# A change to a kernel

A Trainium2 kernel in Tile for eight cores. Each change is traced through the code before it is run; then its result is given, and at the end why.

## The inputs

From the reference program:

~~~python
kernel_name = 'mk_audio_tower_d1_tok_audfeat256_r4_fd2af5'
~~~

The reference program's inputs, by name, type and shape, before any split over the cores:

~~~text
x: bfloat16 [32, 750, 64]
L0_tok_w: bfloat16 [5, 1, 64]
L0_tok_b: bfloat16 [64]
L0_tok_gamma: bfloat16 [64]
L0_tok_beta: bfloat16 [64]
L0_tok_alpha: bfloat16 [64]
L0_attn_f_in_w: bfloat16 [256, 64]
L0_attn_f_conv_w: bfloat16 [128, 4]
L0_attn_f_conv_b: bfloat16 [128]
L0_attn_f_xproj_w: bfloat16 [48, 128]
L0_attn_f_dt_w: bfloat16 [128, 16]
L0_attn_f_dt_b: bfloat16 [128]
L0_attn_f_A_log: bfloat16 [128, 16]
L0_attn_f_D: bfloat16 [128]
L0_attn_f_out_w: bfloat16 [64, 128]
L0_attn_b_in_w: bfloat16 [256, 64]
L0_attn_b_conv_w: bfloat16 [128, 4]
L0_attn_b_conv_b: bfloat16 [128]
L0_attn_b_xproj_w: bfloat16 [48, 128]
L0_attn_b_dt_w: bfloat16 [128, 16]
L0_attn_b_dt_b: bfloat16 [128]
L0_attn_b_A_log: bfloat16 [128, 16]
L0_attn_b_D: bfloat16 [128]
L0_attn_b_out_w: bfloat16 [64, 128]
L0_ffn_gate_w: bfloat16 [64, 8]
L0_ffn_gate_b: bfloat16 [8]
L0_ffn_W1: bfloat16 [8, 64, 128]
L0_ffn_b1: bfloat16 [8, 128]
L0_ffn_W2: bfloat16 [8, 128, 64]
L0_ffn_b2: bfloat16 [8, 64]
~~~

## The kernel

This version passes the check below.

~~~python
import itertools
import concourse.bass as bass
import concourse.tile as tile
from concourse import mybir
from concourse.replica_groups import get_cc_xor_peer_info
BF = mybir.dt.bfloat16
F32 = mybir.dt.float32
ACT = mybir.ActivationFunctionType
ALU = mybir.AluOpType
PSUM = bass.MemoryType.PSUM
DRAM = bass.MemoryType.DRAM
T = 375
K = 188
TP = 2 * K
R = 192
NB = 4
NG = 4
NS = 16
E = 8
P4 = 94
def input_shard_spec():
    return {"x": (("core_a", "core_b", "hbm"), None, None)}
def kernel(tc, ins, outs):
    nc = tc.nc
    out = outs[0]
    with tc.tile_pool(name="cst", bufs=1) as cst, \
            tc.tile_pool(name="wk", bufs=2) as wk, \
            tc.tile_pool(name="it", bufs=2) as it, \
            tc.tile_pool(name="dr", bufs=1, space=DRAM) as dr, \
            tc.tile_pool(name="pg", bufs=3, space=PSUM) as pg, \
            tc.tile_pool(name="pb", bufs=3, space=PSUM) as pb, \
            tc.tile_pool(name="py", bufs=2, space=PSUM) as py:
        Kern(nc, tc, ins, out, cst, wk, it, dr, pg, pb, py).run()
def flat(ap):
    n = len(ap.shape)
    names = " ".join("abcdefg"[: n - 1])
    return ap.rearrange("p %s -> p (%s)" % (names, names)) if n > 2 else ap
class Kern:
    def __init__(self, nc, tc, ins, out, cst, wk, it, dr, pg, pb, py):
        self.__dict__.update(locals())
    def gps(self, shape, dt=F32):
        return self.pg.tile(shape, dt, name="g", tag="g")
    def exp_table(self):
        self.nc.scalar.preload_act_table_set("natural_log_exp_and_others")
    def setup(self):
        nc, cst, ins = self.nc, self.cst, self.ins
        V = nc.vector
        self.xr = [cst.tile([125, 2, 6 * 64], BF, name="xr%d" % i) for i in range(2)]
        def load_x(eng, i):
            eng.dma_start(self.xr[i][:],
                          ins["x"][2 * i:2 * i + 2, :, :].rearrange("b (p j) c -> p b (j c)", j=6))
        def row(ap):
            return ap.rearrange("(o c) -> o c", o=1)
        idf = cst.tile([128, 128], F32, name="idf")
        nc.gpsimd.memset(idf[:], 0.0)
        nc.gpsimd.affine_select(out=idf[:], in_=idf[:], compare_op=ALU.not_equal, fill=1.0, base=0,
                                pattern=[[-1, 128]], channel_multiplier=1)
        load_x(nc.sync, 0)
        self.prow = cst.tile([9, 64], BF, name="prow")
        nc.scalar.dma_start(self.prow[0:5, :], ins["L0_tok_w"][:, 0, :])
        for r, nm in enumerate(("b", "gamma", "beta", "alpha")):
            (nc.scalar if r % 2 else nc.sync).dma_start(self.prow[5 + r:6 + r, :], row(ins["L0_tok_" + nm][:]))
        self.inw, self.cw, self.al, self.xp, self.dtw, self.ow, self.vrow = {}, {}, {}, {}, {}, {}, {}
        for d in ("f", "b"):
            pre = "L0_attn_%s_" % d
            e1, e2 = (nc.sync, nc.gpsimd) if d == "f" else (nc.sync, nc.sync)
            self.inw[d] = cst.tile([128, 2, 64], BF, name="inw" + d)
            self.cw[d] = cst.tile([128, 4], BF, name="cw" + d)
            self.xp[d] = cst.tile([48, 128], BF, name="xp" + d)
            self.dtw[d] = cst.tile([128, 16], BF, name="dtw" + d)
            self.vrow[d] = cst.tile([3, 128], BF, name="vrow" + d)
            self.al[d] = cst.tile([128, 16], BF, name="al" + d)
            self.ow[d] = cst.tile([64, 128], BF, name="ow" + d)
            e1.dma_start(self.inw[d][:], ins[pre + "in_w"][:, :].rearrange("(s p) c -> p s c", p=128))
            e2.dma_start(self.cw[d][:], ins[pre + "conv_w"][:, :])
            for r, nm in enumerate(("conv_b", "dt_b", "D")):
                (e1 if r == 1 else e2).dma_start(self.vrow[d][r:r + 1, :], row(ins[pre + nm][:]))
            e1.dma_start(self.xp[d][:], ins[pre + "xproj_w"][:, :])
            e2.dma_start(self.dtw[d][:], ins[pre + "dt_w"][:, :])
            e2.dma_start(self.al[d][:], ins[pre + "A_log"][:, :])
            e1.dma_start(self.ow[d][:], ins[pre + "out_w"][:, :])
            if d == "f":
                load_x(nc.sync, 1)
        self.w1 = cst.tile([128, E, 128], BF, name="w1")
        self.gw = cst.tile([128, 2, E], BF, name="gw")
        V.memset(self.gw[:], 0.0)
        for s in range(2):
            nc.sync.dma_start(self.w1[64 * s:64 * s + 64, :, :], ins["L0_ffn_W1"][:, :, :].rearrange("e c h -> c e h"))
            nc.sync.dma_start(self.gw[64 * s:64 * s + 64, s, :], ins["L0_ffn_gate_w"][:, :])
        self.b1 = cst.tile([E, 128], BF, name="b1")
        nc.sync.dma_start(self.b1[:], ins["L0_ffn_b1"][:, :])
        self.w2 = cst.tile([128, E, 64], BF, name="w2")
        nc.sync.dma_start(self.w2[:], ins["L0_ffn_W2"][:, :, :].rearrange("e h c -> h e c"))
        self.b2 = cst.tile([64, 2, 256], BF, name="b2")
        nc.gpsimd.memset(self.b2[:], 0.0)
        for i in range(4):
            for b in range(2):
                r = (2 * i + b) * E
                nc.sync.dma_start(self.b2[r:r + E, b, 64 * i:64 * i + 64], ins["L0_ffn_b2"][:, :])
        self.gb = cst.tile([P4, E], BF, name="gb")
        nc.sync.dma_start(self.gb[:], ins["L0_ffn_gate_b"][:].partition_broadcast(P4))
        self.bof = cst.tile([128, 128], F32, name="bof")
        V.memset(self.bof[:], 0.0)
        V.memset(self.bof[0:64, 0:64], -1.0 / 64)
        V.memset(self.bof[64:128, 64:128], -1.0 / 64)
        self.ones = cst.tile([128, TP], BF, name="ones")
        V.memset(self.ones[:], 1.0)
        self.zero = cst.tile([128, 256], BF, name="zero")
        V.memset(self.zero[:], 0.0)
        self.eps3 = cst.tile([128, 1], F32, name="eps3")
        V.memset(self.eps3[:], 1e-3)
        self.eps5 = cst.tile([128, 1], F32, name="eps5")
        V.memset(self.eps5[:], 1e-5)
        self.exp_table()
        self.xT = [cst.tile([128, 756], BF, name="xT%d" % i) for i in range(2)]
        self.h = [cst.tile([128, TP], BF, name="h%d" % i) for i in range(2)]
        self.xn = [cst.tile([128, 384], BF, name="xn%d" % i) for i in range(2)]
        for i in range(2):
            V.memset(self.xT[i][:, 0:1], 0.0)
            V.memset(self.xT[i][:, 751:756], 0.0)
            V.memset(self.h[i][:, T:TP], 0.0)
            V.memset(self.xn[i][:, 0:3], 0.0)
            V.memset(self.xn[i][:, 3 + TP:], 0.0)
        self.idb = cst.tile([128, 128], BF, name="idb")
        V.tensor_copy(self.idb[:], idf[:])
        self.junk = self.pb.tile([128, TP], F32, name="junk", tag="pbt")
        self.warm(11)
        self.blk = {0: self.gather(0)}
        pp = self.gps([128, 16])
        prow2 = cst.tile([9, 2, 64], BF, name="prow2")
        V.tensor_copy(prow2[:], self.prow[:].rearrange("r (o c) -> r o c", o=1).broadcast_to([9, 2, 64]))
        nc.tensor.matmul(pp[:, 0:9], flat(prow2[:]), self.idb[0:9, 0:9], start=True, stop=True)
        self.pc = cst.tile([128, 9], F32, name="pc")
        V.tensor_copy(self.pc[:], pp[:, 0:9])
        self.dg = cst.tile([128, 6, 128], BF, name="dg")
        for k in range(6):
            V.tensor_scalar_mul(self.dg[:, k, :], self.idb[:], self.pc[:, k:k + 1])
        self.oma = cst.tile([128, 1], F32, name="oma")
        self.bob = cst.tile([128, 128], BF, name="bob")
        self.cen = cst.tile([128, 128], BF, name="cen")
        self.idf = idf
    def setup_g(self):
        V = self.nc.vector
        V.tensor_scalar(self.oma[:], self.pc[:, 8:9], -1.0, 1.0, ALU.mult, ALU.add)
        yield
        V.tensor_scalar_mul(self.bob[:], self.bof[:], -1.0)
        yield
        V.tensor_add(self.cen[:], self.idf[:], self.bof[:])
        yield
    def buffers(self):
        cst, G = self.cst, self.nc.gpsimd
        self.dtu = [cst.tile([128, 2, 2, R], BF, name="dtu%d" % i) for i in range(4)]
        self.stg = [cst.tile([16, 5 * 2 * R], BF, name="stg%d" % i) for i in range(2)]
        self.apair = [cst.tile([128, NG, 2, R], F32, name="apair%d" % i) for i in range(3)]
        self.afl = [cst.tile([128, NG, 2, 2, R], BF, name="afl%d" % i) for i in range(3)]
        self.hs = [cst.tile([128, NG * 2 * R + 4], BF, name="hs%d" % i) for i in range(2)]
        for t in self.stg:
            G.memset(t[:], 0.0)
        for t in self.dtu + self.apair + self.afl:
            G.memset(t[:][..., 0:2], 0.0)
            G.memset(t[:][..., 2 + K:], 0.0)
        for t in self.hs:
            G.memset(t[:, 0:4], 0.0)
            G.memset(t[:, NG * 2 * R:], 0.0)
    def warm(self, n):
        for _ in range(n):
            self.nc.tensor.matmul(self.junk[:], self.zero[:, 0:128], self.ones[:, 0:TP], start=True, stop=True)
    def wps(self, shape, dt=F32):
        return self.py.tile(shape, dt, name="wps", tag="y")
    def weights_g(self, d):
        nc, cst = self.nc, self.cst
        W = self.W[d] = {}
        cwf = cst.tile([128, 4], F32, name="cwf" + d)
        nc.vector.tensor_copy(cwf[:], self.cw[d][:])
        A = W["A"] = cst.tile([128, 16], F32, name="A" + d)
        nc.scalar.activation(A[:], self.al[d][:], ACT.Exp)
        wt = cst.tile([128, 5, 2, 64], BF, name="wt" + d)
        for j in range(4):
            nc.vector.tensor_scalar_mul(
                wt[:, j, :, :], self.inw[d][:, 0:1, :].broadcast_to([128, 2, 64]), cwf[:, j:j + 1])
            yield
        nc.vector.tensor_copy(wt[:, 4, :, :], self.inw[d][:, 1:2, :].broadcast_to([128, 2, 64]))
        ps = self.wps([128, 5, 128], BF)
        for j in range(5):
            nc.tensor.transpose(ps[:, j, :], flat(wt[:, j, :, :]), self.idb[:])
        ps2 = W["ps2"] = self.wps([128, 512], BF)
        nc.tensor.transpose(ps2[:, 0:48], self.xp[d][:], self.idb[0:48, 0:48])
        nc.tensor.transpose(ps2[0:16, 128:256], self.dtw[d][:], self.idb[:])
        nc.tensor.transpose(ps2[:, 384:387], self.vrow[d][:], self.idb[0:3, 0:3])
        yield
        nc.vector.tensor_scalar_mul(A[:], A[:], -1.0)
        yield
        dtT = cst.tile([16, 128], BF, name="dtT" + d)
        nc.vector.tensor_copy(dtT[:], ps2[0:16, 128:256])
        ps3 = self.wps([128, 128])
        nc.tensor.matmul(ps3[:], self.xp[d][0:16, :], dtT[:], start=True, stop=True)
        yield
        wT = W["wT"] = cst.tile([128, 5, 128], BF, name="wT" + d)
        nc.vector.tensor_copy(wT[:], ps[:])
        yield
        vc = W["vc"] = cst.tile([128, 3], F32, name="vc" + d)
        nc.vector.tensor_copy(vc[:], ps2[:, 384:387])
        W["cb"], W["db"] = vc[:, 0:1], vc[:, 1:2]
        xpT = W["xpT"] = cst.tile([128, 48], BF, name="xpT" + d)
        nc.vector.tensor_copy(xpT[:], ps2[:, 0:48])
        yield
        wd = W["wd"] = cst.tile([128, 128], BF, name="wd" + d)
        nc.vector.tensor_copy(wd[:], ps3[:])
        yield
    def late_weights_g(self):
        nc, cst = self.nc, self.cst
        for d in "fb":
            W = self.W[d]
            dd = W["dd"] = cst.tile([128, 128], BF, name="dd" + d)
            nc.vector.tensor_scalar_mul(dd[:], self.idb[:], W["vc"][:, 2:3])
            yield
        for d in "fb":
            W = self.W[d]
            ps = self.gps([128, 64], BF)
            nc.tensor.transpose(ps[:], self.ow[d][:], self.idb[0:64, 0:64])
            ps3 = self.gps([128, 64])
            nc.tensor.matmul(ps3[:], self.ow[d][:], self.cen[0:64, 0:64], start=True, stop=True)
            cow = cst.tile([128, 3, 64], BF, name="cow" + d)
            nc.gpsimd.memset(cow[:], 0.0)
            W["cow"] = flat(cow[:])
            yield 2
            owT = W["owT"] = cst.tile([128, 64], BF, name="owT" + d)
            nc.vector.tensor_scalar_mul(owT[:], ps[:], 0.5)
            nc.vector.tensor_scalar_mul(cow[:, 1, :], ps3[:], 0.5)
            yield
        pb1 = self.gps([128, E], BF)
        nc.tensor.transpose(pb1[:], self.b1[:], self.idb[0:E, 0:E])
        yield 2
        self.b1c = cst.tile([128, E], F32, name="b1c")
        nc.vector.tensor_copy(self.b1c[:], pb1[:])
    def gather(self, bp):
        blk = self.wk.tile([125, 6, 2, 64], BF, name="blk", bufs=1)
        self.nc.vector.tensor_copy(blk[:], self.xr[bp][:].rearrange("p b (j c) -> p j b c", j=6))
        return blk
    def front_g(self, bp):
        nc, wk = self.nc, self.wk
        xT, h, xn = self.xT[bp], self.h[bp], self.xn[bp]
        xTv = xT[:, 1:751].rearrange("c (p j) -> c j p", j=6)
        blk = self.blk.pop(bp, None)
        if blk is None:
            blk = self.gather(bp)
            yield
        pts = []
        for g in range(2):
            ps = self.gps([128, 3, 128])
            for j in range(3):
                nc.tensor.matmul(ps[:, j, 0:125], flat(blk[:, 3 * g + j, :, :]), self.idb[0:125, 0:125],
                                 start=True, stop=True)
            pts.append(ps)
        yield 2
        nc.scalar.activation(xTv[:, 3:6, :], pts[1][:, :, 0:125], ACT.Copy)
        nc.vector.tensor_copy(xTv[:, 0:3, :], pts[0][:, :, 0:125])
        yield 2
        pc = self.gps([128, TP])
        for k in range(5):
            rhs = xT[:, k:k + 752].rearrange("c (k q two) -> c q k two", q=2, two=2)[:, :, :, 0]
            nc.tensor.matmul(pc[:].rearrange("c (q k) -> c q k", q=2), self.dg[:, k, :], rhs,
                             start=(k == 0), stop=False)
        nc.tensor.matmul(pc[:], self.dg[:, 5, :], self.ones[:], start=False, stop=True)
        yield 3
        st = wk.tile([128, 6], F32, name="st")
        nc.vector.bn_stats(st[:], pc[:, 0:T])
        mv = wk.tile([128, 4], F32, name="mv")
        nc.vector.bn_aggr(mv[:, 0:2], st[:])
        yield
        nc.vector.scalar_tensor_tensor(mv[:, 1:2], mv[:, 0:1], mv[:, 0:1], mv[:, 1:2], ALU.mult, ALU.add)
        pm = self.gps([128, 4])
        nc.tensor.matmul(pm[:, 0:2], self.bof[:], mv[:, 0:2], start=True, stop=True)
        yield 2
        gm = wk.tile([128, 10], F32, name="gm")
        nc.vector.tensor_copy(gm[:, 0:2], pm[:, 0:2])
        nc.vector.scalar_tensor_tensor(gm[:, 3:4], gm[:, 0:1], gm[:, 0:1], gm[:, 1:2], ALU.mult, ALU.add)
        nc.scalar.activation(gm[:, 4:5], gm[:, 3:4], ACT.Ln, bias=self.eps3[:], scale=-1.0)
        nc.scalar.activation(gm[:, 5:6], gm[:, 4:5], ACT.Exp, scale=-0.5)
        yield 2
        nc.vector.tensor_mul(gm[:, 6:7], gm[:, 5:6], self.pc[:, 6:7])
        nc.vector.scalar_tensor_tensor(gm[:, 7:8], gm[:, 0:1], gm[:, 6:7], self.pc[:, 7:8], ALU.mult, ALU.add)
        rl = wk.tile([128, TP], F32, name="rl", tag="rl", bufs=1)
        nc.scalar.activation(rl[:, 0:T], pc[:, 0:T], ACT.Relu, bias=gm[:, 7:8], scale=gm[:, 6:7])
        nc.vector.tensor_scalar_mul(gm[:, 8:10], gm[:, 6:8], self.pc[:, 8:9])
        a1 = wk.tile([128, TP], F32, name="a1", tag="a1", bufs=1)
        nc.vector.tensor_scalar(a1[:, 0:T], pc[:, 0:T], gm[:, 8:9], gm[:, 9:10], ALU.mult, ALU.add)
        yield 2
        nc.vector.scalar_tensor_tensor(h[:, 0:T], rl[:, 0:T], self.oma[:], a1[:, 0:T], ALU.mult, ALU.add)
        ph = self.gps([128, TP])
        nc.tensor.matmul(ph[:], self.cen[:], h[:], start=True, stop=True)
        rs = self.rstd(ph)
        yield 4
        nc.vector.tensor_mul(xn[:, 3:3 + TP].rearrange("c (k q) -> c q k", q=2),
                             ph[:].rearrange("c (q k) -> c q k", q=2),
                             rs[:].rearrange("c (q k) -> c q k", q=2))
        yield
    def rstd(self, ph):
        nc, wk = self.nc, self.wk
        sq = wk.tile([128, TP], BF, name="sq", bufs=1)
        nc.scalar.activation(sq[:], ph[:], ACT.Square)
        pq = self.gps([128, TP])
        if self.k < 0:
            self.warm(1)
        nc.tensor.matmul(pq[:], self.bob[:], sq[:], start=True, stop=True)
        lv = wk.tile([128, TP], F32, name="lv", tag="rl", bufs=1)
        nc.scalar.activation(lv[:], pq[:], ACT.Ln, bias=self.eps5[:])
        rs = wk.tile([128, TP], F32, name="rs", tag="a1", bufs=1)
        nc.scalar.activation(rs[:], lv[:], ACT.Exp, scale=-0.5)
        return rs
    def mov(self, u, b, off):
        v = self.xn[u["bp"]][64 * b:64 * b + 64, off:off + TP]
        return v.rearrange("c (k q) -> c q k", q=2)
    def proj_u(self, u, b):
        nc, w = self.nc, u["w"]
        if b == 0:
            u["U"] = self.wk.tile([128, 2, TP], BF, name="U", bufs=3)
        hb = slice(64 * b, 64 * b + 64)
        pu = self.gps([128, 2, K])
        for j in range(4):
            off = j if u["fwd"] else 6 - j
            nc.tensor.matmul(pu[:], w["wT"][hb, j, :], self.mov(u, b, off), start=(j == 0), stop=(j == 3))
        nc.scalar.activation(u["U"][:, b, :], flat(pu[:]), ACT.Silu, bias=w["cb"])
    def proj_z(self, u, b):
        nc, w = self.nc, u["w"]
        if b == 0:
            u["Z"] = self.cst.tile([128, 2, TP], BF, name="Z%d" % u["u"])
        hb = slice(64 * b, 64 * b + 64)
        pz = self.gps([128, 2, K])
        nc.tensor.matmul(pz[:], w["wT"][hb, 4, :], self.mov(u, b, 3), start=True, stop=True)
        nc.scalar.activation(u["Z"][:, b, :], flat(pz[:]), ACT.Silu)
    def delta(self, u, b):
        nc, cst, w, U, fwd = self.nc, self.cst, u["w"], u["U"], u["fwd"]
        if b == 0:
            u["dl"] = self.wk.tile([128, 2, 2, K], F32, name="dl", bufs=3)
        pd = self.gps([128, TP])
        nc.tensor.matmul(pd[:], w["wd"][:], U[:, b, :], start=True, stop=True)
        src = pd[:].rearrange("c (q k) -> c q k", q=2)
        if not fwd:
            src = src[:, ::-1, :]
        nc.scalar.activation(u["dl"][:, :, b, :], src, ACT.Softplus, bias=w["db"])
    def bc_rows(self, u, x, b, alloc=None):
        nc, w, U, fwd = self.nc, u["w"], u["U"], u["fwd"]
        stg = self.stg[u["u"] % 2]
        p = (alloc or self.gps)([16, 2, K])
        nc.tensor.matmul(flat(p[:]), w["xpT"][:, 16 + 16 * x:32 + 16 * x], U[:, b, :], start=True, stop=True)
        o = x * 4 * R + b * R + 2
        pitch = 2 * R + (0 if x == 0 else (1 if fwd else -1))
        dst = stg[:, o:o + 2 * pitch].rearrange("n (s f) -> n s f", s=2)[:, :, 0:K]
        return lambda: nc.vector.tensor_copy(dst, p[:] if fwd else p[:, ::-1, :])
    def bc_store(self, u, x):
        if x == 0:
            u["sc"] = self.dr.tile([2, NS, 4 * R], BF, name="sc%d" % u["u"])
        self.nc.sync.dma_start(u["sc"][x], self.stg[u["u"] % 2][:, x * 4 * R:(x + 1) * 4 * R])
        u["stored", x] = True
        for k in u.get(("wanted", x), ()):
            self.load(k, x)
    def side_engine(self, u):
        return self.nc.gpsimd if u["u"] else self.nc.vector
    def gate_sum(self, u):
        dl = u["dl"]
        u["dp"] = self.wk.tile([128, 2, K], F32, name="dp", bufs=3)
        self.side_engine(u).tensor_add(u["dp"][:], dl[:, 0, :, :], dl[:, 1, :, :])
    def gate_mul(self, u, b):
        nc, dl, U, fwd = self.nc, u["dl"], u["U"], u["fwd"]
        dtu = u["dtu"] = self.dtu[u["u"]]
        uv = U[:, b, :].rearrange("c (q k) -> c q k", q=2)
        if not fwd:
            uv = uv[:, ::-1, :]
        eng = self.side_engine(u)
        eng.tensor_mul(dtu[:, :, b, 2:2 + K], dl[:, :, b, :], uv)
        if not fwd:
            eng.memset(dtu[:, 0, b, 2 + K - 1:2 + K], 0.0)
    def gate_cb(self, u):
        stg = self.stg[u["u"] % 2]
        v = stg[:, 0:8 * R].rearrange("n (x s b r) -> n x s b r", x=2, s=2, b=2)
        u["CB"] = self.wk.tile([16, 2, K], BF, name="CB", bufs=2)
        self.side_engine(u).tensor_mul(u["CB"][:], v[:, 0, 0, :, 2:2 + K], v[:, 1, 0, :, 2:2 + K])
    def prep_g(self, units, zs):
        while self.tick % 8 != 1:
            yield
        self.hold = True
        jobs = [(self.proj_u, u, b) for u in units for b in range(2)]
        jobs += [(self.proj_z, u, b) for u in zs for b in range(2)]
        yield from self.paced(jobs, 2)
        yield from self.paced([(self.delta, u, b) for u in units for b in range(2)], 1)
        self.exp_table()
        self.hold = False
        for u in units:
            yield from self.rows_g(u)
    def rows_g(self, u):
        for x in range(2):
            cps = [self.bc_rows(u, x, b) for b in range(2)]
            if x == 0:
                self.gate_sum(u)
                self.gate_mul(u, 0)
            else:
                self.gate_mul(u, 1)
            yield 3
            for c in cps:
                c()
                yield
            self.bc_store(u, x)
        self.gate_cb(u)
        yield
    @staticmethod
    def paced(jobs, lead):
        for i, (f, *a) in enumerate(jobs):
            f(*a)
            if i == 1:
                yield lead
            elif i % 2:
                yield
    def open_unit(self, u, b):
        nc, w, U = self.nc, u["w"], u["U"]
        pcb = self.gps([128, K])
        nc.tensor.matmul(pcb[:], self.ones[0:16, 0:128], u["CB"][:, b, :], start=True, stop=True)
        y = self.py.tile([128, 2, K], F32, name="y", tag="y")
        uv = U[:, b, :].rearrange("c (q k) -> c q k", q=2)
        if not u["fwd"]:
            uv = uv[:, ::-1, :]
        nc.tensor.matmul(y[:], w["dd"][:], uv, start=True, stop=False)
        u.setdefault("y", []).append(y)
        def own():
            cd = self.wk.tile([128, K], BF, name="cd")
            nc.vector.tensor_mul(cd[:], pcb[:], u["dtu"][:, 0, b, 2:2 + K])
            nc.tensor.matmul(y[:, 0, :], self.idb[:], cd[:], start=False, stop=False)
        return own
    def close_unit(self, u, b):
        yz = u["Z"][:, b, :].rearrange("c (q k) -> c q k", q=2)
        yv = u["y"][b][:] if u["fwd"] else u["y"][b][:, ::-1, :]
        self.nc.vector.tensor_mul(yz, yv, yz)
    def exp_chunk(self, k, n):
        nc = self.nc
        u, g = self.us[k // 4], k % 4
        ap, af, A = self.apair[k % 3], self.afl[k % 3], u["w"]["A"]
        s = A[:, NG * g + n:NG * g + n + 1]
        nc.scalar.activation(af[:, n, :, :, 2:2 + K], u["dl"][:], ACT.Exp, scale=s)
        nc.scalar.activation(ap[:, n, :, 2:2 + K], u["dp"][:], ACT.Exp, scale=s)
    def load(self, k, x, n0=0):
        if k >= 16:
            return
        u, g = self.us[k // 4], k % 4
        if ("stored", x) not in u:
            u.setdefault(("wanted", x), []).append(k)
            return
        t = self.it.tile([128, NG, 2, 2 * R], BF, name="BC"[x] + "t")
        self.BC[x][k] = t
        src = u["sc"][x, NG * g + n0:NG * g + NG].rearrange("n f -> (n f)")
        self.nc.sync.dma_start(t[:, n0:].rearrange("p n s f -> p (n s f)"), src.partition_broadcast(128))
    def inputs(self, k):
        if k >= 16:
            return
        u = self.us[k // 4]
        bt = self.bt[k] = self.it.tile([128, NG, 2, 2 * R], BF, name="bt")
        if k == 0:
            return
        dv = u["dtu"][:].rearrange("p s b (o r) -> p o (s b r)", o=1).broadcast_to([128, NG, 4 * R])
        self.nc.gpsimd.tensor_tensor(bt[:].rearrange("p n s f -> p n (s f)"), dv,
                                     self.BC[0][k][:].rearrange("p n s f -> p n (s f)"), ALU.mult)
    def spread(self, n):
        ps = []
        for s in range(2):
            p = self.pb.tile([128, 2 * R], F32, name="spread", tag="pbt")
            self.nc.tensor.matmul(p[:], self.idb[0:16, n:n + 1].broadcast_to([16, 128]),
                                  self.stg[0][:, s * 2 * R:(s + 1) * 2 * R], start=True, stop=True)
            ps.append(p)
        return ps
    def inputs_first(self, n, ps):
        nc, u, bt = self.nc, self.us[0], self.bt[0]
        for s in range(2):
            nc.vector.tensor_tensor(bt[:, n, s, :], u["dtu"][:, s].rearrange("p b r -> p (b r)"), ps[s][:], ALU.mult)
    def inputs_rest(self):
        u, h = self.us[0], slice(2, NG)
        dv = u["dtu"][:].rearrange("p s b (o r) -> p o (s b r)", o=1).broadcast_to([128, 2, 4 * R])
        self.nc.gpsimd.tensor_tensor(self.bt[0][:, h].rearrange("p n s f -> p n (s f)"), dv,
                                     self.BC[0][0][:, h].rearrange("p n s f -> p n (s f)"), ALU.mult)
    def first_step(self, k, ns=None):
        if ns is None:
            ns = slice(0, NG)
        if k not in self.t1:
            self.t1[k] = self.it.tile([128, NG, 2 * R], BF, name="t1")
        self.nc.vector.tensor_tensor(self.t1[k][:, ns, :], self.afl[k % 3][:, ns, 1].rearrange("p n b r -> p n (b r)"),
                                     self.bt[k][:, ns, 0, :], ALU.mult)
    def keep_clock(self, u, b):
        nc = self.nc
        nc.tensor.matmul(flat(u["y"][b][:]), self.zero[:, 0:128], self.ones[:], start=False, stop=False)
    def order(self, k):
        return list(range(NG)) if self.us[k // 4]["fwd"] else list(range(NG - 1, -1, -1))
    def add(self, k, n):
        nc = self.nc
        p = self.pbt[k, n] = self.pb.tile([128, 2 * R], F32, name="pbt", tag="pbt")
        nc.tensor.matmul(p[:], self.idb[:], self.bt[k][:, n, 1, :], start=True, stop=False)
        nc.tensor.matmul(p[:], self.idb[:], self.t1[k][:, n, :], start=False, stop=True)
    def scan(self, k, n):
        nc, p = self.nc, self.pbt[k, n]
        hs, apf = self.hs[k % 2], flat(self.apair[k % 3][:])
        o = 2 + n * 2 * R
        a = apf[:, n * 2 * R:(n + 1) * 2 * R]
        if self.us[k // 4]["fwd"]:
            nc.vector.tensor_tensor_scan(hs[:, o + 1:o + 1 + 2 * R], a, p[:], 0.0, ALU.mult, ALU.add)
        else:
            nc.vector.tensor_tensor_scan(hs[:, o - 1:o - 1 + 2 * R][:, ::-1], a[:, ::-1], p[:, ::-1],
                                         0.0, ALU.mult, ALU.add)
    def outputs(self, k, part):
        nc, it = self.nc, self.it
        u, g = self.us[k // 4], k % 4
        hv = self.hs[k % 2][:, 2:2 + NG * 2 * R].rearrange("p (n f) -> p n f", n=NG)
        Ct = self.BC[1][k]
        V = nc.vector
        if part == 0:
            self.q = it.tile([128, NG, 2 * R], BF, name="q", bufs=1)
            V.tensor_tensor(self.q[:], self.afl[k % 3][:, :, 0].rearrange("p n b r -> p n (b r)"), hv, ALU.mult)
            self.q_done = k
            return
        s = 2 - part
        if part == 1:
            self.pr = it.tile([128, 2, NG, 2, R], BF, name="pr")
        pr = self.pr
        V.tensor_tensor(pr[:, s].rearrange("p n b r -> p n (b r)"), hv if s else self.q[:], Ct[:, :, s, :], ALU.mult)
        o = 2 if s == 0 else (3 if u["fwd"] else 1)
        last = g == NS // NG - 1 and s == 0
        for b in range(2):
            self.keep_clock(u, b)
            for n in range(NG):
                nc.tensor.matmul(u["y"][b][:, s, :], self.idb[:], pr[:, s, n, b, o:o + K],
                                 start=False, stop=last and n == NG - 1)
    @staticmethod
    def tok(ap, i):
        o = (i % 2) * K + i // 2
        return ap[:, o:o + 2 * P4 - 1:2]
    def ffn_g(self, bp):
        nc, wk, tok = self.nc, self.wk, self.tok
        us, h, fin = self.us[2 * bp:2 * bp + 2], self.h[bp], self.fin
        tail = bp == 1
        yield 4
        ph = self.gps([128, TP])
        nc.tensor.matmul(ph[:], self.cen[:], h[:], start=True, stop=False)
        for b in range(2):
            for n, u in enumerate(us):
                cow = u["w"]["cow"]
                nc.tensor.matmul(ph[:], cow[:, 64:192] if b == 0 else cow[:, 0:128], u["Z"][:, b, :],
                                 start=False, stop=(n == 1 and b == 1))
        rs = self.rstd(ph)
        yield 5
        x2 = wk.tile([128, TP], BF, name="x2", bufs=1)
        nc.vector.tensor_mul(x2[:], ph[:], rs[:])
        G8 = [P4, 8, E]
        pl = self.gps(G8)
        for i in range(4):
            nc.tensor.matmul(pl[:, 2 * i:2 * i + 2, :], tok(x2, i), flat(self.gw[:]), start=True, stop=True)
        gs, po = [[], []], {}
        def expert(b, e):
            hb = slice(64 * b, 64 * b + 64)
            if tail:
                p1 = self.pb.tile([128, TP], F32, name="p1", tag="pbt")
            else:
                p1 = self.gps([128, TP])
            nc.tensor.matmul(p1[:], self.w1[hb, e, :], x2[hb, :], start=True, stop=True)
            ge = wk.tile([128, TP], BF, name="ge%d_%d" % (b, e), bufs=1)
            gs[b].append(ge)
            nc.scalar.activation(ge[:], p1[:], ACT.Gelu, bias=self.b1c[:, e:e + 1])
        def open_out(b):
            hb = slice(64 * b, 64 * b + 64)
            po[b] = self.gps([P4, 4, 64])
            nc.tensor.matmul(flat(po[b][:]), cwT[:], self.b2[:, b, :], start=True, stop=False)
            for i in range(4):
                nc.tensor.matmul(po[b][:, i, :], tok(h, i), self.idb[:, hb], start=False, stop=False)
                for u in us:
                    nc.tensor.matmul(po[b][:, i, :], tok(u["Z"][:, b, :], i), u["w"]["owT"][:], start=False, stop=False)
        def second(b, i):
            p2 = self.py.tile([P4, E, 64], F32, name="p2", tag="y") if tail else self.gps([P4, E, 64])
            for e in range(E):
                nc.tensor.matmul(p2[:, e, :], tok(gs[b][e], i), self.w2[:, e, :], start=(e == 0), stop=(e == E - 1))
            return p2
        def weigh(b, i, p2):
            wy = wk.tile([P4, E, 64], BF, name="wy")
            c = cw[:, 2 * i + b, :].rearrange("p (e o) -> p e o", o=1).broadcast_to([P4, E, 64])
            nc.vector.tensor_mul(wy[:], p2[:], c)
            return wy
        def total(b, i, wy):
            for e in range(E):
                nc.tensor.matmul(po[b][:, i, :], self.idb[0:P4, 0:P4], wy[:, e, :], start=False,
                                 stop=(i == 3 and e == E - 1))
        jobs = [(n // 8, n % 8) for n in range(16)]
        def more(n=2):
            for be in jobs[:n]:
                expert(*be)
            del jobs[:n]
        if tail:
            more(3)
        yield 2
        lg = wk.tile(G8, F32, name="lg", bufs=1)
        nc.vector.tensor_tensor(lg[:], pl[:], self.gb[:].rearrange("p (o e) -> p o e", o=1).broadcast_to(G8), ALU.add)
        m8 = wk.tile(G8, F32, name="m8", bufs=1)
        for i in range(8):
            nc.vector.max(m8[:, i, :], lg[:, i, :])
            if i % 4 == 3:
                yield
        lc = wk.tile(G8, F32, name="lc", bufs=1)
        nc.vector.tensor_sub(lc[:], lg[:], m8[:, :, 0:1].broadcast_to(G8))
        mk = wk.tile(G8, F32, name="mk", bufs=1)
        nc.vector.tensor_tensor(mk[:], lg[:], m8[:, :, 1:2].broadcast_to(G8), ALU.is_ge)
        while not tail and self.tick % 8 != 1:
            yield
        self.hold = True
        th = wk.tile(G8, F32, name="th", bufs=1)
        nc.scalar.activation(th[:], lc[:], ACT.Tanh, scale=0.5)
        more()
        yield 2
        more(1)
        den = wk.tile(G8, F32, name="den", bufs=1)
        nc.vector.tensor_scalar(den[:], th[:], -1.0, 1.0, ALU.mult, ALU.add)
        nc.vector.reciprocal(den[:], den[:])
        ex = wk.tile(G8, F32, name="ex", bufs=1)
        nc.vector.scalar_tensor_tensor(ex[:], th[:], 1.0, den[:], ALU.add, ALU.mult)
        yield
        more()
        sm = wk.tile([P4, 16], F32, name="sm", bufs=1)
        nc.vector.reduce_sum(sm[:, 0:8], ex[:], axis=mybir.AxisListType.X)
        nc.vector.tensor_mul(mk[:], mk[:], ex[:])
        nc.vector.reciprocal(sm[:, 8:16], sm[:, 0:8])
        cw = wk.tile(G8, F32, name="cwt", bufs=1)
        nc.vector.tensor_mul(cw[:], mk[:], sm[:, 8:16].rearrange("p (i o) -> p i o", o=1).broadcast_to(G8))
        cwb = wk.tile([P4, 64], BF, name="cwb", bufs=1)
        nc.vector.tensor_copy(cwb[:], flat(cw[:]))
        yield
        pcw = self.gps([64, P4])
        nc.tensor.matmul(pcw[:], cwb[:], self.idb[0:P4, 0:P4], start=True, stop=True)
        more()
        yield
        cwT = wk.tile([64, P4], BF, name="cwT", bufs=1)
        nc.vector.tensor_copy(cwT[:], pcw[:])
        if not tail:
            while jobs:
                more()
                yield
            self.exp_table()
            self.hold = False
            yield 5
        for b in range(2):
            open_out(b)
            p2 = second(b, 0)
            yield 2
            pend = None
            for i in range(4):
                more()
                nxt = second(b, i + 1) if i < 3 else None
                wy = weigh(b, i, p2)
                if pend:
                    total(*pend)
                pend = (b, i, wy)
                p2 = nxt
                yield 2
            total(*pend)
            yield 2
            nc.vector.tensor_copy(fin[:, 2 * bp + b, :], flat(po[b][:]))
            yield
    def send(self, cc, sem, lo, n, every):
        nc, tc = self.nc, self.tc
        mine = self.fin[:, lo:lo + n, :]
        out = self.out.rearrange("(r s) t c -> s r t c", s=4)
        def store(src, r0, cnt):
            for b in range(n):
                o = out[lo + b, r0:r0 + cnt]
                nc.sync.dma_start(o[:, 0:372, :].rearrange("r (p i) c -> p r (i c)", i=4), src[0:93, :, b, :])
                nc.sync.dma_start(o[:, 372:375, :].rearrange("r (p i) c -> p r (i c)", i=3), src[93:94, :, b, 0:192])
        for arm in tc.SwitchCoreId([mybir.EngineType.Pool, mybir.EngineType.SP]):
            rank, node = arm.logical % 8, arm.node_id_4
            if rank == 0:
                inc = 0
                for r in range(1, 8):
                    inc += bin(get_cc_xor_peer_info(arm.logical + r, r, node_id_4=node).peer_dma_mask).count("1")
                if lo == 0:
                    cc.wait_entry_barrier(synchronizes=[every[:]])
                store(mine.rearrange("p (r b) f -> p r b f", r=1), 0, 1)
                cc.wait_inc(sem, inc, acquire=[every[:]])
                store(every[:], 1, 7)
            else:
                peer = get_cc_xor_peer_info(arm.logical, rank, node_id_4=node)
                cc.remote_dma(every[:, rank - 1], mine, remote_sem=sem, pid=peer.peer_pid,
                              routing_id=peer.peer_routing_id, dma_engine_mask=peer.peer_dma_mask)
    def point(self):
        for s in self.sides:
            if s["wait"] > 0:
                s["wait"] -= 1
                continue
            while s["jobs"] and s["jobs"][0][0] <= self.k:
                try:
                    s["wait"] = (next(s["jobs"][0][1]) or 1) - 1
                    break
                except StopIteration:
                    s["jobs"].pop(0)
        self.tick += 1
        if not self.hold:
            self.chunk()
    def chunk(self):
        if self.exps and self.exps[0][0] <= self.q_done + 3 and "dp" in self.us[self.exps[0][0] // 4]:
            self.exp_chunk(*self.exps.pop(0))
    def run(self):
        nc, tc, cst = self.nc, self.tc, self.cst
        with tc.manual_schedule():
            self.setup()
            self.fin = cst.tile([P4, NB, 256], BF, name="fin")
            self.every = [cst.tile([P4, 7, n, 256], BF, name="every%d" % i) for i, n in enumerate((2, 1, 1))]
            self.W, self.BC, self.bt, self.t1, self.pbt = {}, ({}, {}), {}, {}, {}
            self.hold, self.q_done, self.k, self.tick = False, -1, -1, 0
            self.buffers()
            fill = itertools.chain(self.setup_g(), self.weights_g("f"), self.weights_g("b"))
            fills, warms = (3, 0, 6, 0, 1, 2, 0, 9, 0), (2, 0, 4, 0, 4, 0, 4, 4, 0)
            for n, _ in enumerate(self.front_g(0)):
                for _ in range(fills[n]):
                    next(fill, None)
                self.warm(warms[n])
            us = self.us = [dict(u=2 * bp + q, bp=bp, fwd=(q == 0), d="fb"[q]) for bp in range(2) for q in range(2)]
            W = self.W
            us[0]["w"] = us[2]["w"] = W["f"]
            u = us[0]
            for b in range(2):
                self.proj_u(u, b)
            for _ in fill:
                pass
            us[1]["w"] = us[3]["w"] = W["b"]
            for b in range(2):
                self.proj_u(us[1], b)
            cps = [self.bc_rows(u, 0, b, self.wps) for b in range(2)]
            for c in cps:
                c()
            self.bc_store(u, 0)
            for v in us[:2]:
                for b in range(2):
                    self.delta(v, b)
            self.exp_table()
            self.inputs(0)
            spread = self.spread(0)
            cps = [self.bc_rows(u, 1, b, self.wps) for b in range(2)]
            for c in cps:
                c()
            self.load(0, 0, 2)
            self.load(1, 0)
            self.bc_store(u, 1)
            self.load(0, 1)
            self.gate_sum(u)
            for b in range(2):
                self.gate_mul(u, b)
            self.exps = [(k, n) for k in range(16) for n in self.order(k)]
            for n in range(2 * NG):
                self.chunk()
            self.inputs_rest()
            for n in range(2):
                self.inputs_first(n, spread)
                if n == 0:
                    spread = self.spread(1)
                self.first_step(0, slice(n, n + 1))
                self.add(0, n)
            self.inputs(1)
            self.sides = [dict(wait=0, jobs=jobs) for jobs in (
                [(0, self.late_weights_g()), (0, self.rows_g(us[1])), (3, self.prep_g(us[2:4], us))],
                [(0, self.front_g(1)), (8, self.ffn_g(0))])]
            for k in range(16):
                self.k = k
                u = us[k // 4]
                self.load(k + 2, 0)
                self.load(k + 1, 1)
                if k:
                    self.inputs(k + 1)
                o = self.order(k)
                own = []
                for i, n in enumerate(o):
                    if k == 0 and i == 1:
                        self.gate_cb(u)
                    self.scan(k, n)
                    if k == 0 and i < 2:
                        self.first_step(0, slice(2 + i, 3 + i))
                        self.add(0, 2 + i)
                    if k and i == 0:
                        self.add(k, o[3])
                    if k % 4 == 0:
                        if k and i > 1:
                            self.close_unit(us[k // 4 - 1], i - 2)
                        if i == 3:
                            own.append(self.open_unit(u, 0))
                    self.point()
                if k + 1 < 16:
                    while self.exps and self.exps[0][0] <= k + 1:
                        self.exp_chunk(*self.exps.pop(0))
                    self.first_step(k + 1)
                    for n in self.order(k + 1)[:3]:
                        self.add(k + 1, n)
                    if k % 4 == 0:
                        own.append(self.open_unit(u, 1))
                    self.point()
                for part in range(3):
                    self.outputs(k, part)
                    if own:
                        own.pop(0)()
                    self.point()
            for s in self.sides:
                for _, g in s["jobs"]:
                    for _ in g:
                        pass
            self.junk = self.gps([128, TP])
            self.warm(4)
            for b in range(2):
                self.close_unit(us[3], b)
            self.k = -1
            for i, _ in enumerate(self.ffn_g(1)):
                if i < 3:
                    self.warm((0, 4, 1)[i])
        with tc.collective(replica_groups=[list(range(8))], shared_outs=[e[:] for e in self.every], sems=3) as cc:
            for i, (lo, n) in enumerate(((0, 2), (2, 1), (3, 1))):
                self.send(cc, cc.sems[i], lo, n, self.every[i])
~~~

## The check

Each version is built for the chip and then run in the instruction-level simulator with its race detector on. The run must end, and the outputs must be finite and agree with the reference within bounds. A version can fail by a data race, a semaphore race, a deadlock, NaN or inf, wrong values, a read of memory that it has not written, or a refusal by the build. The simulator fills memory that was never written with NaN and refuses most reads of bytes that still belong to an earlier tile. Tile gives a tile its slot at its first write; tiles of one tag take their slots in the order in which the code first writes them, while other ready work may be reordered; a deadlock over slots is found when the kernel is built. The race detector takes semaphore waits and drains, with what follows from them, as order. Queue order serves between TensorE's matmuls and transposes, except in the row-tile case below; on another engine it does not order a compute instruction's write after an earlier compute instruction's read, whatever the distance. It also counts as data races, when nothing orders them, two engines on one PSUM bank and 32-partition quadrant, reads included; two matmuls from different row tiles of one tiling mode into one bank and quadrant; and two Pool instructions in which different Q7 cores both read or both write the same 16 partitions, the cores being counted from each operand's start partition. A wait on an engine's compute instruction covers its earlier compute instructions. Most reads of SBUF or PSUM bytes last written under another tensor's name are refused, padding included.

## Change 1, to the kernel above

~~~diff
--- before.py
+++ after.py
@@ -212,21 +212,20 @@
         for d in "fb":
             W = self.W[d]
             dd = W["dd"] = cst.tile([128, 128], BF, name="dd" + d)
-            nc.vector.tensor_scalar_mul(dd[:], self.idb[:], W["vc"][:, 2:3])
+            nc.gpsimd.tensor_scalar_mul(dd[:], self.idb[:], W["vc"][:, 2:3])
             yield
         for d in "fb":
             W = self.W[d]
-            ps = self.gps([128, 64], BF)
-            nc.tensor.transpose(ps[:], self.ow[d][:], self.idb[0:64, 0:64])
-            ps3 = self.gps([128, 64])
-            nc.tensor.matmul(ps3[:], self.ow[d][:], self.cen[0:64, 0:64], start=True, stop=True)
+            ps = self.gps([128, 2, 64])
+            nc.tensor.matmul(ps[:, 0, :], self.ow[d][:], self.idb[0:64, 0:64], start=True, stop=True)
+            nc.tensor.matmul(ps[:, 1, :], self.ow[d][:], self.cen[0:64, 0:64], start=True, stop=True)
             cow = cst.tile([128, 3, 64], BF, name="cow" + d)
             nc.gpsimd.memset(cow[:], 0.0)
             W["cow"] = flat(cow[:])
             yield 2
             owT = W["owT"] = cst.tile([128, 64], BF, name="owT" + d)
-            nc.vector.tensor_scalar_mul(owT[:], ps[:], 0.5)
-            nc.vector.tensor_scalar_mul(cow[:, 1, :], ps3[:], 0.5)
+            nc.scalar.activation(owT[:], ps[:, 0, :], ACT.Copy, scale=0.5)
+            nc.scalar.activation(cow[:, 1, :], ps[:, 1, :], ACT.Copy, scale=0.5)
             yield
         pb1 = self.gps([128, E], BF)
         nc.tensor.transpose(pb1[:], self.b1[:], self.idb[0:E, 0:E])
@@ -235,7 +234,7 @@
         nc.vector.tensor_copy(self.b1c[:], pb1[:])
     def gather(self, bp):
         blk = self.wk.tile([125, 6, 2, 64], BF, name="blk", bufs=1)
-        self.nc.vector.tensor_copy(blk[:], self.xr[bp][:].rearrange("p b (j c) -> p j b c", j=6))
+        (self.nc.gpsimd if bp else self.nc.vector).tensor_copy(blk[:], self.xr[bp][:].rearrange("p b (j c) -> p j b c", j=6))
         return blk
     def front_g(self, bp):
         nc, wk = self.nc, self.wk
@@ -254,7 +253,10 @@
             pts.append(ps)
         yield 2
         nc.scalar.activation(xTv[:, 3:6, :], pts[1][:, :, 0:125], ACT.Copy)
-        nc.vector.tensor_copy(xTv[:, 0:3, :], pts[0][:, :, 0:125])
+        if bp:
+            nc.scalar.activation(xTv[:, 0:3, :], pts[0][:, :, 0:125], ACT.Copy)
+        else:
+            nc.vector.tensor_copy(xTv[:, 0:3, :], pts[0][:, :, 0:125])
         yield 2
         pc = self.gps([128, TP])
         for k in range(5):
@@ -284,7 +286,10 @@
         nc.scalar.activation(rl[:, 0:T], pc[:, 0:T], ACT.Relu, bias=gm[:, 7:8], scale=gm[:, 6:7])
         nc.vector.tensor_scalar_mul(gm[:, 8:10], gm[:, 6:8], self.pc[:, 8:9])
         a1 = wk.tile([128, TP], F32, name="a1", tag="a1", bufs=1)
-        nc.vector.tensor_scalar(a1[:, 0:T], pc[:, 0:T], gm[:, 8:9], gm[:, 9:10], ALU.mult, ALU.add)
+        if bp:
+            nc.scalar.activation(a1[:, 0:T], pc[:, 0:T], ACT.Identity, bias=gm[:, 9:10], scale=gm[:, 8:9])
+        else:
+            nc.vector.tensor_scalar(a1[:, 0:T], pc[:, 0:T], gm[:, 8:9], gm[:, 9:10], ALU.mult, ALU.add)
         yield 2
         nc.vector.scalar_tensor_tensor(h[:, 0:T], rl[:, 0:T], self.oma[:], a1[:, 0:T], ALU.mult, ALU.add)
         ph = self.gps([128, TP])
@@ -301,7 +306,7 @@
         nc.scalar.activation(sq[:], ph[:], ACT.Square)
         pq = self.gps([128, TP])
         if self.k < 0:
-            self.warm(1)
+            self.warm(2)
         nc.tensor.matmul(pq[:], self.bob[:], sq[:], start=True, stop=True)
         lv = wk.tile([128, TP], F32, name="lv", tag="rl", bufs=1)
         nc.scalar.activation(lv[:], pq[:], ACT.Ln, bias=self.eps5[:])
@@ -347,7 +352,10 @@
         o = x * 4 * R + b * R + 2
         pitch = 2 * R + (0 if x == 0 else (1 if fwd else -1))
         dst = stg[:, o:o + 2 * pitch].rearrange("n (s f) -> n s f", s=2)[:, :, 0:K]
-        return lambda: nc.vector.tensor_copy(dst, p[:] if fwd else p[:, ::-1, :])
+        src = p[:] if fwd else p[:, ::-1, :]
+        if u["u"]:
+            return lambda: nc.scalar.activation(dst, src, ACT.Copy)
+        return lambda: nc.vector.tensor_copy(dst, src)
     def bc_store(self, u, x):
         if x == 0:
             u["sc"] = self.dr.tile([2, NS, 4 * R], BF, name="sc%d" % u["u"])
@@ -390,15 +398,14 @@
             yield from self.rows_g(u)
     def rows_g(self, u):
         for x in range(2):
-            cps = [self.bc_rows(u, x, b) for b in range(2)]
             if x == 0:
                 self.gate_sum(u)
-                self.gate_mul(u, 0)
-            else:
-                self.gate_mul(u, 1)
-            yield 3
-            for c in cps:
-                c()
+            for b in range(2):
+                copy = self.bc_rows(u, x, b)
+                if x == b:
+                    self.gate_mul(u, x)
+                yield 2
+                copy()
                 yield
             self.bc_store(u, x)
         self.gate_cb(u)
@@ -800,13 +807,13 @@
                     for _ in g:
                         pass
             self.junk = self.gps([128, TP])
-            self.warm(4)
+            self.warm(6)
             for b in range(2):
                 self.close_unit(us[3], b)
             self.k = -1
             for i, _ in enumerate(self.ffn_g(1)):
                 if i < 3:
-                    self.warm((0, 4, 1)[i])
+                    self.warm((0, 9, 5)[i])
         with tc.collective(replica_groups=[list(range(8))], shared_outs=[e[:] for e in self.every], sems=3) as cc:
             for i, (lo, n) in enumerate(((0, 2), (2, 1), (3, 1))):
                 self.send(cc, cc.sems[i], lo, n, self.every[i])
~~~

### Trace

**1. The hunks in order.**
- `late_weights_g`, `dd`: moves from Vector to Pool; SBUF operands `idb` and `vc`.
- `late_weights_g`, `ps`/`ps3`: two `g` tiles become one fp32 `[128,2,64]` (512 bytes, one bank). The transpose becomes a matmul by the identity, and both evacuations go to ACT with `scale=0.5`.
- `gather`: on Pool for `bp=1`.
- `front_g`: for `bp=1`, the `pts[0]` copy and `a1` go to ACT.
- `rstd`: two warm matmuls instead of one when `self.k < 0`.
- `bc_rows`: returned copy on ACT for units 1 to 3.
- `rows_g`: one `g` tile at a time, and different yields.
- `run`: larger `warm` counts at the tail.

**2. Pool operations.** `dd` reads `idb` (bf16) and `W["vc"][:, 2:3]` (fp32), both SBUF and both written in setup or `weights_g`, which `for _ in fill` exhausts beforehand. `gather(1)` reads `xr[1]` and writes `blk`, both SBUF. The Trainium skill's PSUM page bars Pool from PSUM, and no operand here is in PSUM. All operands start at partition 0, so core *k* keeps partitions 16k onwards and no two cores meet. `blk` has `bufs=1`; gather(1) waits for the PE reads of block 0, all written in `front_g(0)`. The pattern is 125 partitions with free dims 6, 2, 64. These close.

**3. The merged `ps`.** Could the second `start=True` spoil the first? By the PSUM page it clears bits over the bank, not data, and nothing accumulates into `ps[:, 0, :]` afterwards. Both matmuls use K=64 rows from partition 0 (`ow[d]` is `[64,128]`), hence the same row tile. Result: `ow.T @ I` is `[128,64]`, the old transpose exactly, now in fp32. Scaling by 0.5 and rounding to bf16 gives the same numbers. `cow[:, 1, :]` is written by ACT after the Pool memset of the same tile; that is a tracked write-after-write. Both ACT reads come after both matmuls on the bank.

**4. `a1` and `xT` on ACT.** `Identity` computes `scale*in+bias` with `gm[:, 8:9]` and `gm[:, 9:10]`, written on the line above by Vector; this matches mult then add. Both pointers are fp32 `[128,1]`, as in the Relu line. The ScalarE page lists copy as a filler of every table set and gives identity a budget of 1 ULP, so values hold. The slot `a1` (`bufs=1`) last held `rs` of `front_g(0)`, read by Vector in the `xn` multiply; that reader precedes the new write in the code. The two xT writes cover j 3:6 and 0:3, which are disjoint.

**5. Side A timeline, eight points per k.** Tick 0: `dd` f; 1: `dd` b; 2: `ps` f; 4: evacuated; 5: `ps` b; 7: evacuated; 8: `pb1`; 10: `b1c`, then `rows_g(us[1])` starts with `gate_sum`, p(0,0) and `gate_mul` 0. Copy at 12; p(0,1) at 13, copy 15; store x=0 and p(1,0) at 16, copy 18; p(1,1) and `gate_mul` 1 at 19, copy 21; store x=1 and `gate_cb` at 22. `x == b` holds for (0,0) and (1,1), so both halves of `dtu` are written.

**6. Is anything consumed before that?** `load(4, 0)` is called at k=2, before tick 16's point, while `("stored", 0)` is missing. It goes to `wanted`, and `bc_store` calls it at tick 16; `load(5, 0)` follows at k=3, so tag order stays 2, 3, 4, 5. `load(4, 1)` at k=3 (from tick 24) finds x=1 stored at 22. `inputs(4)` at k=3 needs `dtu` from 10 and 19. `open_unit` at k=4 needs `CB` from 22. All are in time.

**7. Units 2 and 3.** `prep_g` starts at tick 24 and passes its `tick % 8` test at 25. Twelve projection jobs run at 25, 27, 28, 29, 30, 31; deltas at 32 and 33; rows of unit 2 from 34 (stores 40 and 46), unit 3 from 47 (stores 53 and 59). `load(8, 0)` comes at tick 48 and `inputs(8)` at 56. Unit 3 is first loaded at k=10, tick 80. `CB` has two slots: unit 3's at 59 replaces unit 1's, read by `open_unit` at ticks 35 and 36. `dp` of unit 3 at 47 replaces unit 0's, whose last exps are for k=3. No margin is crossed.

**8. Can the three `g` slots deadlock?** Side B: `pts` pair at tick 1, read at 3; `pc` at 5, last read 13; `pm` at 9, read 11; `ph` and `pq` at 15, `ph` read at 19.
- Tick 2: pts0, pts1 and `ps` f fill all three. Just before tick 3, `open_unit` writes `pcb`, a fourth, ahead of the reads that free a slot. Those are now ACT copies of tick 3. ACT ahead of them holds only exp chunks up to k=2, each in a fresh `k % 3` buffer, and their sources exist. The copies need PE matmuls issued at tick 1, before `pcb`, which need the Pool gather of tick 0, and that needs nothing later. So PE waits, ACT proceeds, no cycle.
- Tick 4 adds the second `pcb`; pts are free by then. Tick 5: `ps` f and the first `pcb` have been read, so `ps` b and `pc` fit.

**9. Slots later.** Tick 10: `pc` and `pm` live, `pb1` just read, so p(0,0) takes that slot. A strict rotation would instead give it `pc`'s slot, with the ACT copy at 12 ahead of ACT's `pc` reads at 13. The same rotation would give the passing version's eleventh successor `pc`'s slot too, with a Vector copy ahead of Vector's `a1`; since that version builds, slots come from whatever is free. Under that rule tick 13 has `pc` and p(0,1); tick 15 copies p(0,1) before `ph` and `pq`; tick 16 has `ph` and p(1,0). At 35 and 36 two `pcb` and one row tile make three. Never above three from tick 4 on in these spans, fewer than the four before.

**10. ACT copies into `stg`.** PSUM source, bf16 SBUF destination, element aligned; the reversed source is the same view form that `delta` gives ACT. Earlier readers of `stg[1]` and `stg[0]` (store DMAs, Pool `gate_cb`, spread matmuls) precede the new writes in code and are on other engines, so tracked waits cover them. `exp_table()` precedes `rows_g`, and copy is in every set.

**11. Warm matmuls.** `warm` rewrites `self.junk`. In `front_g(0)` it is the setup tile, before `spread` takes `pbt`. At the tail it is a `g` tile, touched at the same points as before (segments 0 to 2), only more often. Same engine, zeros, never read. No new tile.

**12. Weighing.** The riskiest change is the tick-3 `pcb` slot wait combined with ACT now doing the `pts[0]` copy; it closes because that copy depends only on the tick-1 matmuls. The remaining doubt is the slot choice at tick 10, which rests on the passing build. No race, missing write or illegal operand was found. Forecast: the version passes.

Verdict before the run: it passes the check (chance of passing: 88 in 100).

### Result

The version passed the check.

## Why change 1 passed

A near version deadlocked:

~~~text
concourse.bass_interp.DeadlockException: Deadlock detected!
Tile g_759 (needed by I-760, InstMatmult from kernel.py::311) is waiting for a slot of tag 'g' (without tag= or offset=, a tile's tag is its name) of pool 'pg' (bufs=3); all of that tag's slots are held by g_748, g_750, g_755.
If the tiles on a line above must be live at the same time, raise bufs= for their tag or give some of them another tag.
Core 0, ins I-762, InstActivation from kernel.py::313 deadlocked waiting for instruction I-760, InstMatmult from kernel.py::311 to complete in instruction I-762
[cut]
~~~

From that version to this one:

~~~diff
--- before.py
+++ after.py
@@ -217,8 +217,7 @@
         for d in "fb":
             W = self.W[d]
-            ps = self.gps([128, 64], BF)
-            nc.tensor.transpose(ps[:], self.ow[d][:], self.idb[0:64, 0:64])
-            ps3 = self.gps([128, 64])
-            nc.tensor.matmul(ps3[:], self.ow[d][:], self.cen[0:64, 0:64], start=True, stop=True)
+            ps = self.gps([128, 2, 64])
+            nc.tensor.matmul(ps[:, 0, :], self.ow[d][:], self.idb[0:64, 0:64], start=True, stop=True)
+            nc.tensor.matmul(ps[:, 1, :], self.ow[d][:], self.cen[0:64, 0:64], start=True, stop=True)
             cow = cst.tile([128, 3, 64], BF, name="cow" + d)
             nc.gpsimd.memset(cow[:], 0.0)
@@ -226,6 +225,6 @@
             yield 2
             owT = W["owT"] = cst.tile([128, 64], BF, name="owT" + d)
-            nc.scalar.activation(owT[:], ps[:], ACT.Copy, scale=0.5)
-            nc.scalar.activation(cow[:, 1, :], ps3[:], ACT.Copy, scale=0.5)
+            nc.scalar.activation(owT[:], ps[:, 0, :], ACT.Copy, scale=0.5)
+            nc.scalar.activation(cow[:, 1, :], ps[:, 1, :], ACT.Copy, scale=0.5)
             yield
         pb1 = self.gps([128, E], BF)
@@ -400,13 +399,12 @@
     def rows_g(self, u):
         for x in range(2):
-            cps = [self.bc_rows(u, x, b) for b in range(2)]
             if x == 0:
                 self.gate_sum(u)
-                self.gate_mul(u, 0)
-            else:
-                self.gate_mul(u, 1)
-            yield 3
-            for c in cps:
-                c()
+            for b in range(2):
+                copy = self.bc_rows(u, x, b)
+                if x == b:
+                    self.gate_mul(u, x)
+                yield 2
+                copy()
                 yield
             self.bc_store(u, x)
~~~

The place most likely to break was point 15, where `front_g(1)` writes `ph` and then `pq` from tag `g` (`bufs=3`). In the passing version, side A runs first at that point and only issues `copy()` for its one live row tile. The next `bc_rows` comes at point 16, so at most `ph`, `pq` and one row tile are live. ACT's copy also stands ahead of `lv`. The line that keeps it right is `copy = self.bc_rows(u, x, b)` followed by `yield 2` and `copy()` inside the `b` loop.

The near version built both row tiles first (`cps = [...]`, `yield 3`). At point 15 its x=1 pair was written, then `ph`, then `pq` as a fourth. The pair's ACT copies came at 18 and 19, behind the `lv` activation. That ACT instruction waits for the `pq` matmul, `pq` waits for a slot, and the slots wait for copies behind `lv`. `ph` stays live until the `xn` multiply, which needs `rs`.

The message fits. I-760 is the `pq` matmul, I-762 is the `lv` activation, and g_748, g_750, g_755 are likely the two row tiles and `ph`. The rule, from the message and the code, is that three slots cannot release if the releasing reads queue behind the waiter's dependent. Change 1's base kernel had four live there too, but its copies ran on Vector.

On a chip. No chip run of this version is shown, and a pass in the simulator leaves that open.

The trace in hindsight. The forecast was right. Step 9 decided it: "tick 15 copies p(0,1) before `ph` and `pq`", while in the near version two row tiles, the x=1 pair, were still uncopied there. A recount of the points in steps 5 to 9 agrees. Step 10 has one detail wrong: `side_engine` puts unit 0's `gate_cb` on Vector, not on Pool; that is still another engine than ACT, so its conclusion stands. Step 12 ranks the tick-3 `pcb` wait as riskiest; the tighter point was 15, where the near version stopped. Step 9's rejection of a strict rotation holds: p(0,0) would have waited for `pc`'s slot, with its ACT copy at 12 ahead of ACT's `pc` reads at 13, and this version would not have been built. The pass settles that no slot deadlock arises at points 3, 10 or 15.

To carry over. When evacuations of a shared PSUM tag move to another engine, list the tiles live at each point. Check that the reads which free slots do not queue, on that engine, behind an instruction that needs the next tile.
